# A change to a kernel

A Trainium2 kernel in Tile for eight cores. Each change is traced through the code before it is run; then its result is given, and at the end why.

## The inputs

From the reference program:

~~~python
kernel_name = 'mk_adj_preln_d2_adj_512_aa432c'
def setup_float32(seed: int = 0):
    np.random.seed(seed)
    _w = jnp.asarray
    def _rec_inputs():
        import jax
        import jax.numpy as jnp
        _gk = jax.random.key(0)
        x = -0.0003929 + 0.9999 * jax.random.normal(jax.random.fold_in(_gk, 1), (32, 512, 512), jnp.float32)
        _w = (1.0 + jnp.arange(512, dtype=jnp.float32)) ** -0.5
        _w = _w / _w.mean()
        _pij = jnp.clip(0.03125 * _w[:, None] * _w[None, :], 0.0, 1.0)
        _a = jax.random.uniform(jax.random.fold_in(_gk, 2), (32, 512, 512)) < _pij
        _a = jnp.logical_or(_a, jnp.eye(512, dtype=bool))
        _af = _a.astype(jnp.float32)
        _af = _af * jax.random.uniform(jax.random.fold_in(_gk, 3), (32, 512, 512), jnp.float32, 0.05, 1)
        adj = _af
        _nm = jnp.ones((32, 512), dtype=bool)
        nodemask = jnp.where(_nm, 1.0, 0.0).astype(jnp.float32)
        return x, adj, nodemask
    x, adj, nodemask = _rec_inputs()
    def _L0_gnn_setup():
        import jax, jax.numpy as jnp
        import numpy as np
        EPS = 1e-06
        key = jax.random.key(0)
        k1, k2, k3 = jax.random.split(key, 3)
        B, N, F, O = (8, 4096, 512, 512)
        x = jax.random.normal(k1, (B, N, F), dtype=jnp.float32)
        adj = jax.random.uniform(k2, (B, N, N), dtype=jnp.float32)
        W = jax.random.normal(k3, (O, 2 * F), dtype=jnp.float32) * (1.0 / np.sqrt(2 * F))
        return {'x': x, 'adj': adj, 'W': W}
    _L0_gnn_all = _L0_gnn_setup()
    _L0_gnn_in = {k: v for k, v in _L0_gnn_all.items() if k in ('W', )}
    del _L0_gnn_all
    def _L1_gnn_setup():
        import jax, jax.numpy as jnp
        import numpy as np
        B, N, IN_DIM, ATT_DIM = (2, 8192, 512, 512)
        key = jax.random.key(0)
        k1, k2, k3, k4 = jax.random.split(key, 4)
        X = jax.random.normal(k1, (B, N, IN_DIM), dtype=jnp.float32)
        adj = jax.random.uniform(k2, (B, N, N), dtype=jnp.float32)
        mask = jnp.ones((B, N), dtype=jnp.float32)
        Wqk = jax.random.normal(k3, (IN_DIM, 2 * ATT_DIM), dtype=jnp.float32) / np.sqrt(IN_DIM)
        Wv = jax.random.normal(k4, (IN_DIM, IN_DIM), dtype=jnp.float32) / np.sqrt(IN_DIM)
        return {'X': X, 'adj': adj, 'mask': mask, 'Wqk': Wqk, 'Wv': Wv}
    _L1_gnn_all = _L1_gnn_setup()
    _L1_gnn_in = {k: v for k, v in _L1_gnn_all.items() if k in ('Wqk', 'Wv', )}
    del _L1_gnn_all
    return {
        "x": x,
        "adj": adj,
        "nodemask": nodemask,
        "L0_gnn_W": _L0_gnn_in["W"],
        "L1_gnn_Wqk": _L1_gnn_in["Wqk"],
        "L1_gnn_Wv": _L1_gnn_in["Wv"],
    }
def setup_inputs():
    return {k: jnp.asarray(v).astype(jnp.bfloat16) for k, v in setup_float32(0).items()}
~~~

## The kernel

This version passes the check below.

~~~python
from concourse import bass, mybir
from concourse.masks import make_identity
from concourse.libnrt import PhysicalAddress, get_dma_mask_from_physical
from concourse.replica_groups import logical_to_physical_core_id
BF = mybir.dt.bfloat16
F32 = mybir.dt.float32
ACTF = mybir.ActivationFunctionType
ALU = mybir.AluOpType
NB = 4
C = 4
P = 128
N = 512
KB = 1024
HELD = 256
ALL = ("core_a", "core_b", "hbm")
def input_shard_spec():
    return {
        "x": (ALL, None, None),
        "adj": (ALL, None, None),
        "nodemask": (ALL, None),
    }
def _sender_masks(arm):
    base = arm.logical - arm.logical % 8
    root = logical_to_physical_core_id(base)
    masks = [get_dma_mask_from_physical(logical_to_physical_core_id(base + r), root) for r in range(8)]
    return PhysicalAddress.from_phys(root), masks
def kernel(tc, ins, outs):
    from contextlib import ExitStack
    with ExitStack() as ctx:
        _kernel(ctx, tc, ins, outs[0])
def _kernel(ctx, tc, ins, out):
    nc = tc.nc
    x, adj, nodemask = ins["x"], ins["adj"], ins["nodemask"]
    w0, wqk, wv = ins["L0_gnn_W"], ins["L1_gnn_Wqk"], ins["L1_gnn_Wv"]
    inv_scale = float(N) ** -0.5
    const = ctx.enter_context(tc.sbuf_pool(name="const", bufs=1))
    keep = ctx.enter_context(tc.sbuf_pool(name="keep", bufs=1))
    big = ctx.enter_context(tc.sbuf_pool(name="big", bufs=1))
    sm = ctx.enter_context(tc.sbuf_pool(name="sm", bufs=2))
    psum = ctx.enter_context(tc.psum_pool(name="ps", bufs=7))
    psmall = ctx.enter_context(tc.psum_pool(name="pss", bufs=1))
    pid = nc.sync.partition_id()
    is0 = pid == 0
    is0a = nc.scalar.partition_id() == 0
    Z = 56 * KB
    def early(shape, name, kb):
        return big.tile(shape, BF, name=name, offset=Z + kb * KB)
    w0t = early([P, 2 * C, N], "w0t", 0)
    wqkt = early([P, 2 * C, N], "wqkt", 8)
    xs = [early([P, C, N], f"x{b}", 16 + 4 * b) for b in range(NB)]
    ats = [keep.tile([P, C, N], BF, name=f"at{b}") for b in range(NB)]
    x1s = [keep.tile([P, C, N], BF, name=f"x1_{b}") for b in range(NB)]
    h1s = [keep.tile([P, C, N], BF, name=f"h1_{b}") for b in range(NB)]
    h1ts = [keep.tile([P, C * C, P], BF, name=f"h1t{b}") for b in range(NB)]
    wvs = const.tile([P, C, N], BF, name="wvs")
    m = const.tile([P, C, N], BF, name="m")
    maskr = const.tile([NB * C, P], BF, name="maskr")
    maskc = const.tile([P, NB * C], F32, name="maskc")
    nmask = const.tile([P, NB * C], F32, name="nmask")
    epsc = const.tile([P, 1], F32, name="epsc")
    nc.vector.memset(epsc[:], 1e-5)
    def dma_t(out_ap, in_ap):
        return nc.sync.dma_start_transpose(out=out_ap, in_=in_ap)
    def rows_of(t, b):
        return t[b].rearrange("(c p) f -> p c f", p=P)
    def load_x(b):
        return nc.sync.dma_start(out=xs[b][:], in_=rows_of(x, b))
    def load_adj(b):
        return nc.sync.dma_start(out=h1s[b][:], in_=rows_of(adj, b))
    for c, queue in enumerate([nc.sync, nc.scalar, nc.sync, nc.scalar]):
        queue.dma_start(out=xs[0][:, c, :], in_=rows_of(x, 0)[:, c, :])
    nc.scalar.dma_start(out=maskr[:], in_=nodemask[:, :].rearrange("b (c p) -> (b c) p", p=P))
    nc.scalar.preload_act_table_set("natural_log_exp_and_others")
    for d in (C, C + 2):
        dma_t(w0t[:, d : d + 2, :], w0[:, d * P : (d + 2) * P])
    for d in (0, 2):
        for k in (0, C):
            dma_t(wqkt[:, k + d : k + d + 2, :], wqk[:, (k + d) * P : (k + d + 2) * P])
        if d == 0:
            load_x(1)
    dma_t(w0t[:, :C, :], w0[:, :N])
    load_adj(1)
    dma_t(ats[0][:], adj[0])
    load_x(2)
    identb = const.tile([P, P], BF, name="identb")
    make_identity(nc, identb[:])
    identf = const.tile([P, P], F32, name="identf")
    make_identity(nc, identf[:])
    ones = const.tile([P, 1], BF, name="ones")
    nc.vector.memset(ones[:], 1.0)
    warm = const.tile([P, N], BF, name="warm")
    nc.vector.memset(warm[:], 0.0)
    pw = psum.tile([P, N], F32, name="pw", tag="mm")
    for _ in range(8):
        nc.tensor.matmul(pw[:], warm[:, :P], warm[:], start=True, stop=True)
    def in_order(insts):
        for a, b in zip(insts, insts[1:]):
            tc.add_manual_dep(
                b.ins, a.ins.name,
                mybir.DependencyInfo(mybir.DependencyClass.NoSync, mybir.DependencyReason.DATA), reason="in_order",
            )
    def row_stats(src, mv, chunks, after=None):
        for c in chunks:
            st = sm.tile([P, 6], F32, name="st", bufs=4)
            bn = nc.vector.bn_stats(out=st[:], in_=src[:, c, :])
            if c == 0 and after is not None:
                in_order([after, bn])
            nc.vector.bn_aggr(out=mv[:, c, :], in_=st[:])
    def center_relu(src, mv, dst, c):
        return nc.vector.tensor_scalar(
            out=dst[:, c, :], in0=src[:, c, :], scalar1=mv[:, c, 0:1], scalar2=0.0, op0=ALU.subtract, op1=ALU.max
        )
    def inv_std(mv, rs):
        ln = nc.scalar.activation(rs, mv[:, :, 1], ACTF.Ln, bias=epsc[:])
        return ln, nc.scalar.activation(rs, rs, ACTF.Exp, scale=-0.5)
    hts, rdegs, rs0s, rs1s = {}, {}, {}, {}
    def inv_deg(b, deg):
        rdeg = rdegs[b] = sm.tile([P, C], F32, name="rdeg")
        nc.vector.tensor_scalar(out=deg[:], in0=deg[:], scalar1=1e-6, scalar2=None, op0=ALU.max)
        nc.vector.reciprocal(rdeg[:], deg[:])
    def first_g():
        h = early([P, C, N], "h0", 32)
        ht = hts[0] = early([P, C * C, P], "ht0", 40)
        g = gs[0] = early([P, C, N], "g0", 48)
        mv = sm.tile([P, C, 2], F32, name="mv")
        rs = rs0s[0] = const.tile([P, C], F32, name="rs0")
        stats, aggrs, relus, copies = [], [], [], []
        for k in range(C):
            st = sm.tile([P, 6], F32, name="st", bufs=4)
            stats.append(nc.vector.bn_stats(out=st[:], in_=xs[0][:, k, :]))
            aggrs.append(nc.vector.bn_aggr(out=mv[:, k, :], in_=st[:]))
            relus.append(center_relu(xs[0], mv, h, k))
            pt = psum.tile([P, N], BF, name="pt0", tag="mm")
            for f in range(C):
                nc.tensor.transpose(pt[:, f * P : (f + 1) * P], h[:, k, f * P : (f + 1) * P], identb[:])
            copies.append(
                nc.scalar.copy(ht[:, k * C : (k + 1) * C, :], pt[:].rearrange("p (a b) -> p a b", a=C))
            )
            if k:
                g_chunk_mm(ht, k - 1)
        g_chunk_mm(ht, C - 1)
        ln, _ = inv_std(mv[:], rs[:])
        in_order(copies + [ln])
        order = stats[:1]
        for k in range(C):
            order += [aggrs[k]] + stats[k + 1 : k + 2] + [relus[k]]
        in_order(order)
        outs0 = [g_chunk_out(g, i, rs) for i in range(C)]
        in_order(outs0)
        return outs0[-1]
    def prep0(b, act_after=None, dve_after=None):
        h = early([P, C, N], f"h{b}", 32 + 4 * (b % 2))
        ht = hts[b] = early([P, C * C, P], f"ht{b}", 40 + 4 * (b % 2))
        mv = sm.tile([P, C, 2], F32, name="mv")
        rs = sm.tile([P, C], F32, name="rs")
        deg = sm.tile([P, C], F32, name="deg")
        row_stats(xs[b], mv, range(C), dve_after)
        ln, _ = inv_std(mv[:], rs[:])
        if act_after is not None:
            in_order([act_after, ln])
        for c in range(C):
            a = h1s[b][:, c, :]
            if b == 1 and c < 2:
                nc.vector.reduce_sum(out=deg[:, c : c + 1], in_=a, axis=mybir.AxisListType.X)
            else:
                nc.scalar.activation(a, a, ACTF.Copy, accum_out=deg[:, c : c + 1])
        inv_deg(b, deg)
        nc.vector.tensor_mul(rs[:], rs[:], deg[:])
        if b == 1:
            for c in range(C):
                center_relu(xs[b], mv, h, c)
                last = nc.vector.tensor_scalar_mul(h[:, c, :], h[:, c, :], rs[:, c : c + 1])
        else:
            nb = sm.tile([P, C], F32, name="nb")
            nc.vector.scalar_tensor_tensor(
                out=nb[:], in0=mv[:, :, 0], scalar=-1.0, in1=rs[:], op0=ALU.mult, op1=ALU.mult
            )
            for c in range(C):
                last = nc.scalar.activation(
                    h[:, c, :], xs[b][:, c, :], ACTF.Relu, bias=nb[:, c : c + 1], scale=rs[:, c : c + 1]
                )
        return last, dma_t(ht[:], h[:].rearrange("p c f -> p (c f)"))
    gs = {}
    pgs = {}
    def g_chunk_mm(ht, i):
        pg = pgs[i] = psum.tile([P, N], F32, name="pg", tag="mm")
        for f in range(C):
            nc.tensor.matmul(pg[:], ht[:, i * C + f, :], w0t[:, C + f, :], start=f == 0, stop=f == C - 1)
    def g_chunk_out(g, i, scale):
        return nc.scalar.activation(g[:, i, :], pgs[i][:], ACTF.Copy, scale=scale[:, i : i + 1])
    def layer0_g(b):
        g = gs[b] = early([P, C, N], f"g{b}", 48 + 4 * (b % 2))
        for i in range(C):
            g_chunk_mm(hts[b], i)
            g_chunk_out(g, i, rdegs[b])
    def layer0_first():
        at, ht, g = ats[0], hts[0], gs[0]
        x1 = x1s[0]
        for i in range(C):
            po = psum.tile([P, N], F32, name="po", tag="mm")
            for f in range(C):
                nc.tensor.matmul(po[:], ht[:, i * C + f, :], w0t[:, f, :], start=f == 0, stop=f == C - 1)
            nc.scalar.activation(x1[:, i, :], po[:], ACTF.Copy, scale=rs0s[0][:, i : i + 1])
        pd = psmall.tile([P, C], F32, name="pd", tag="small")
        for i in range(C):
            for j in range(C):
                nc.tensor.matmul(
                    pd[:, i : i + 1], at[:, j, i * P : (i + 1) * P], ones[:], start=j == 0, stop=j == C - 1
                )
        deg = sm.tile([P, C], F32, name="deg")
        nc.vector.tensor_copy(deg[:], pd[:])
        inv_deg(0, deg)
        for i in range(C):
            pa = psum.tile([P, N], F32, name="pa", tag="mm")
            for j in range(C):
                nc.tensor.matmul(
                    pa[:], at[:, j, i * P : (i + 1) * P], g[:, j, :], start=j == 0, stop=j == C - 1
                )
            y = sm.tile([P, N], BF, name="y")
            nc.vector.scalar_tensor_tensor(
                out=y[:], in0=pa[:], scalar=rdegs[0][:, i : i + 1], in1=x1[:, i, :], op0=ALU.mult, op1=ALU.add
            )
            nc.vector.tensor_scalar(out=x1[:, i, :], in0=y[:], scalar1=0.0, scalar2=None, op0=ALU.max)
            nc.gpsimd.tensor_add(x1[:, i, :], x1[:, i, :], xs[0][:, i, :])
    def layer0(b):
        at, ht, g = ats[b], hts[b], gs[b]
        for i in range(C):
            po = psum.tile([P, N], F32, name="po", tag="mm")
            for f in range(C):
                nc.tensor.matmul(po[:], ht[:, i * C + f, :], w0t[:, f, :], start=f == 0, stop=False)
            for j in range(C):
                nc.tensor.matmul(po[:], at[:, j, i * P : (i + 1) * P], g[:, j, :], start=False, stop=j == C - 1)
            y = sm.tile([P, N], BF, name="y")
            nc.scalar.activation(y[:], po[:], ACTF.Relu, scale=rdegs[b][:, i : i + 1])
            nc.vector.tensor_add(x1s[b][:, i, :], y[:], xs[b][:, i, :])
    def prep1(b):
        h1 = h1s[b]
        mv = sm.tile([P, C, 2], F32, name="mv")
        rs = rs1s[b] = const.tile([P, C], F32, name=f"rs1_{b}")
        mr = sm.tile([P, C], F32, name="mr")
        row_stats(x1s[b], mv, range(C))
        for c in range(C):
            center_relu(x1s[b], mv, h1, c)
        inv_std(mv[:], rs[:])
        nc.vector.tensor_mul(mr[:], maskc[:, b * C : (b + 1) * C], rs[:])
        dma_t(h1ts[b][:], h1[:].rearrange("p c f -> p (c f)"))
        for c in range(C):
            nc.gpsimd.tensor_scalar_mul(h1[:, c, :], h1[:, c, :], mr[:, c : c + 1])
    def setup_m():
        pqs = [psum.tile([P, N], F32, name="pq", tag="mm") for f in range(C)]
        for d in range(C):
            for f in range(C):
                nc.tensor.matmul(
                    pqs[f][:], wqkt[:, d, f * P : (f + 1) * P], wqkt[:, C + d, :], start=d == 0, stop=d == C - 1
                )
        for f in range(C):
            nc.scalar.copy(m[:, f, :], pqs[f][:])
    def setup_mask():
        pm = psmall.tile([P, NB * C], BF, name="pm", tag="small")
        nc.tensor.transpose(pm[:], maskr[:], identb[0 : NB * C, 0 : NB * C])
        nc.vector.tensor_copy(maskc[:], pm[:])
        nc.vector.tensor_scalar_mul(nmask[:], maskc[:], -inv_scale)
    sems_used = [0]
    def send(cc, b, i, cols):
        o = os[b]
        groups = [(1, 8)] if b < NB - 2 else [(1, 4), (4, 8)]
        sems = cc.sems[sems_used[0] : sems_used[0] + len(groups)]
        sem_first = sems_used[0] == 0
        sems_used[0] += len(groups)
        for arm in tc.SwitchCoreId([mybir.EngineType.Pool], n=128):
            root, masks = _sender_masks(arm)
            r = arm.logical % 8
            if r:
                sem = next(s for s, (lo, hi) in zip(sems, groups) if lo <= r < hi)
                cc.remote_dma(
                    recv[b][:, r - 1, i, cols], o[:, i, cols], remote_sem=sem, pid=root.pnc, routing_id=root.rid,
                    dma_engine_mask=masks[r],
                )
            else:
                if sem_first:
                    cc.wait_entry_barrier(synchronizes=[])
                for sem, (lo, hi) in zip(sems, groups):
                    cc.wait_inc(
                        sem, sum(k.bit_count() for k in masks[lo:hi]), acquire=[recv[b][:, lo - 1 : hi - 1, i, cols]]
                    )
        rows = slice(i * P, (i + 1) * P)
        nc.scalar.dma_start(out=out[b, rows, cols], in_=o[:, i, cols], cond=is0a)
        for lo, hi in groups:
            nc.sync.dma_start(
                out=out[NB * lo + b : NB * hi : NB, rows, cols].rearrange("r p f -> p r f"),
                in_=recv[b][:, lo - 1 : hi - 1, i, cols],
                cond=is0,
            )
    os = {}
    def layer1(b, cc, held):
        x1, at, h1, h1t = x1s[b], ats[b], h1s[b], h1ts[b]
        nm = sm.tile([P, C], F32, name="nm")
        nc.vector.tensor_mul(nm[:], nmask[:, b * C : (b + 1) * C], rs1s[b][:])
        w = sm.tile([P, C], F32, name="w")
        pr = psmall.tile([1, N], F32, name="pr", tag="small")
        mn = sm.tile([1, 1], F32, name="mn")
        def to_row(i):
            return nc.tensor.transpose(pr[:, i * P : (i + 1) * P], w[:, i : i + 1], identf[:])
        for i in range(C):
            rows = slice(i * P, (i + 1) * P)
            pt = psum.tile([P, N], F32, name="pt1", tag="mm")
            for f in range(C):
                nc.tensor.matmul(pt[:], h1t[:, i * C + f, :], m[:, f, :], start=f == 0, stop=f == C - 1)
            ts = sm.tile([P, N], F32, name="ts", tag="y0")
            nc.scalar.copy(ts[:], pt[:])
            if i:
                to_row(i - 1)
            pa = psum.tile([P, N], F32, name="pa1", tag="mm")
            for j in range(C):
                nc.tensor.matmul(pa[:], at[:, j, rows], h1[:, j, :], start=j == 0, stop=j == C - 1)
            junk = sm.tile([P, N], BF, name="junk", bufs=1)
            nc.vector.scalar_tensor_tensor(
                out=junk[:], in0=ts[:], scalar=nm[:, i : i + 1], in1=pa[:], op0=ALU.mult, op1=ALU.mult,
                accum_out=w[:, i : i + 1],
            )
        nc.vector.tensor_reduce(out=mn[:, 0:1], in_=pr[:, : (C - 1) * P], axis=mybir.AxisListType.X, op=ALU.min)
        p = sm.tile([P, C], F32, name="p")
        o = os[b] = keep.tile([P, C, N], BF, name="o", bufs=2)
        chain = []
        class VPart:
            def __init__(self, i, cols=slice(0, N)):
                self.i, self.cols, self.width = i, cols, cols.stop - cols.start
            def matmuls(self, fs):
                if fs[0] == 0:
                    self.pv = psum.tile([P, N], F32, name="pv", tag="mm")
                i = self.i
                return [
                    nc.tensor.matmul(
                        self.pv[:, : self.width], h1t[:, i * C + f, :], wvs[:, f, self.cols],
                        start=f == 0, stop=f == C - 1,
                    )
                    for f in fs
                ]
            def scaled(self):
                self.v = sm.tile([P, N], BF, name="vs", bufs=3)
                return nc.scalar.activation(
                    self.v[:, : self.width], self.pv[:, : self.width], ACTF.Copy,
                    scale=rs1s[b][:, self.i : self.i + 1],
                )
            def finish(self, p):
                i, cols = self.i, self.cols
                inst = nc.vector.scalar_tensor_tensor(
                    out=o[:, i, cols], in0=self.v[:, : self.width], scalar=p[:, i : i + 1], in1=x1[:, i, cols],
                    op0=ALU.mult, op1=ALU.add,
                )
                send(cc, b, i, cols)
                return inst
        every = range(C)
        parts = [VPart(i) for i in range(C - 1)] + [VPart(C - 1, slice(0, HELD))]
        v0, v1 = parts[:2]
        if held:
            chain += held.matmuls(every)
            held.scaled()
            chain += v0.matmuls(every[:2])
            rest = every[2:]
        else:
            chain += v0.matmuls(every[:3])
            rest = every[3:]
        chain.append(to_row(C - 1))
        mx = sm.tile([1, 1], F32, name="mx")
        last = sm.tile([1, P], F32, name="last")
        minimum = nc.vector.tensor_scalar(
            out=last[:], in0=pr[:, (C - 1) * P :], scalar1=0.0, scalar2=mn[:, 0:1], op0=ALU.add, op1=ALU.min,
            accum_out=mx[:],
        )
        e = sm.tile([1, N], BF, name="e", bufs=1)
        z = sm.tile([1, 1], F32, name="z")
        exp = nc.scalar.activation(e[:], pr[:], ACTF.Exp, bias=mx[:], scale=-1.0, accum_out=z[:])
        zr = sm.tile([1, 1], BF, name="zr")
        with nc.allow_low_precision("a factor of bf16 results"):
            nc.vector.reciprocal(zr[:], z[:])
        if held:
            in_order([minimum, held.finish(held.p)])
        chain += v0.matmuls(rest) + v1.matmuls(every)
        in_order([exp, v0.scaled()])
        if not held:
            chain += parts[2].matmuls(every[:1])
        pp = psmall.tile([P, C], F32, name="pp", tag="small")
        for i in range(C):
            chain.append(
                nc.tensor.matmul(pp[:, i : i + 1], e[:, i * P : (i + 1) * P], zr[:], start=True, stop=True)
            )
        v0.finish(pp)
        nc.vector.tensor_copy(p[:], pp[:])
        v1.scaled()
        v1.finish(p)
        for part in parts[2:]:
            done = part is parts[2] and not held
            chain += part.matmuls(every[1:] if done else every)
            part.scaled()
            part.finish(p)
        in_order(chain)
        held = VPart(C - 1, slice(HELD, N))
        held.p = p
        return held
    g0_done = first_g()
    setup_m()
    h1_done, h1_sent = prep0(1, act_after=g0_done)
    after_prep1 = tc.cur_priority
    load_adj(2)
    chain = [h1_sent, dma_t(ats[1][:], adj[1]), load_x(3), load_adj(3), dma_t(ats[2][:], adj[2])]
    layer0_first()
    after_first = tc.cur_priority
    layer0_g(1)
    with tc.high_priority(offset=tc.cur_priority - after_prep1):
        _, h2_sent = prep0(2, dve_after=h1_done)
    setup_mask()
    layer0(1)
    chain += [
        h2_sent,
        dma_t(ats[3][:], adj[3]),
        nc.sync.dma_start(out=wvs[:], in_=wv[:, :].rearrange("(c p) d -> p c d", p=P)),
    ]
    in_order(chain)
    layer0_g(2)
    prep1(0)
    with tc.high_priority(offset=tc.cur_priority - after_first):
        prep0(3)
    layer0(2)
    layer0_g(3)
    prep1(1)
    prep1(2)
    layer0(3)
    prep1(3)
    fence = const.tile([P, NB], BF, name="fence")
    for b in range(NB):
        nc.gpsimd.tensor_copy(fence[:, b : b + 1], h1ts[b][:, C * C - 1, P - 1 : P])
    recv = [big.tile([P, 7, C, N], BF, name=f"recv{b}", offset=28 * KB * b) for b in range(NB)]
    with tc.collective(
        replica_groups=[list(range(8))], shared_outs=[t[:] for t in recv], sems=6 * (C + 1)
    ) as cc:
        held = None
        for b in range(NB):
            held = layer1(b, cc, held)
        held.matmuls(range(C))
        held.scaled()
        held.finish(held.p)
~~~

## The check

Each version is built for the chip and then run in the instruction-level simulator with its race detector on. The run must end, and the outputs must be finite and agree with the reference within bounds. A version can fail by a data race, a semaphore race, a deadlock, NaN or inf, wrong values, a read of memory that it has not written, or a refusal by the build. The simulator fills memory that was never written with NaN and refuses most reads of bytes that still belong to an earlier tile. Tile gives a tile its slot at its first write; tiles of one tag take their slots in the order in which the code first writes them, while other ready work may be reordered; a deadlock over slots is found when the kernel is built.

## Change 1, to the kernel above

~~~diff
--- before.py
+++ after.py
@@ -99,10 +99,12 @@
                 b.ins, a.ins.name,
                 mybir.DependencyInfo(mybir.DependencyClass.NoSync, mybir.DependencyReason.DATA), reason="in_order",
             )
-    def row_stats(src, mv, chunks, after=None):
+    def row_stats(src, mv, chunks, after=None, name=None):
         for c in chunks:
             st = sm.tile([P, 6], F32, name="st", bufs=4)
             bn = nc.vector.bn_stats(out=st[:], in_=src[:, c, :])
+            if name:
+                note(name, bn)
             if c == 0 and after is not None:
                 in_order([after, bn])
             nc.vector.bn_aggr(out=mv[:, c, :], in_=st[:])
@@ -113,16 +115,20 @@
     def inv_std(mv, rs):
         ln = nc.scalar.activation(rs, mv[:, :, 1], ACTF.Ln, bias=epsc[:])
         return ln, nc.scalar.activation(rs, rs, ACTF.Exp, scale=-0.5)
+    steps = {}
+    def note(name, inst):
+        steps.setdefault(name, []).append(inst)
+        return inst
     hts, rdegs, rs0s, rs1s = {}, {}, {}, {}
     def inv_deg(b, deg):
-        rdeg = rdegs[b] = sm.tile([P, C], F32, name="rdeg")
-        nc.vector.tensor_scalar(out=deg[:], in0=deg[:], scalar1=1e-6, scalar2=None, op0=ALU.max)
-        nc.vector.reciprocal(rdeg[:], deg[:])
+        rdeg = rdegs[b] = sm.tile([P, C], F32, name="rdeg", bufs=4)
+        note(f"inv{b}", nc.vector.tensor_scalar(out=deg[:], in0=deg[:], scalar1=1e-6, scalar2=None, op0=ALU.max))
+        note(f"inv{b}", nc.vector.reciprocal(rdeg[:], deg[:]))
     def first_g():
         h = early([P, C, N], "h0", 32)
         ht = hts[0] = early([P, C * C, P], "ht0", 40)
         g = gs[0] = early([P, C, N], "g0", 48)
-        mv = sm.tile([P, C, 2], F32, name="mv")
+        mv = sm.tile([P, C, 2], F32, name="mv", bufs=4)
         rs = rs0s[0] = const.tile([P, C], F32, name="rs0")
         stats, aggrs, relus, copies = [], [], [], []
         for k in range(C):
@@ -151,9 +157,9 @@
     def prep0(b, act_after=None, dve_after=None):
         h = early([P, C, N], f"h{b}", 32 + 4 * (b % 2))
         ht = hts[b] = early([P, C * C, P], f"ht{b}", 40 + 4 * (b % 2))
-        mv = sm.tile([P, C, 2], F32, name="mv")
-        rs = sm.tile([P, C], F32, name="rs")
-        deg = sm.tile([P, C], F32, name="deg")
+        mv = sm.tile([P, C, 2], F32, name="mv", bufs=4)
+        rs = sm.tile([P, C], F32, name="rs", bufs=4)
+        deg = sm.tile([P, C], F32, name="deg", bufs=4)
         row_stats(xs[b], mv, range(C), dve_after)
         ln, _ = inv_std(mv[:], rs[:])
         if act_after is not None:
@@ -163,22 +169,24 @@
             if b == 1 and c < 2:
                 nc.vector.reduce_sum(out=deg[:, c : c + 1], in_=a, axis=mybir.AxisListType.X)
             else:
-                nc.scalar.activation(a, a, ACTF.Copy, accum_out=deg[:, c : c + 1])
+                note(f"deg{b}", nc.scalar.activation(a, a, ACTF.Copy, accum_out=deg[:, c : c + 1]))
         inv_deg(b, deg)
-        nc.vector.tensor_mul(rs[:], rs[:], deg[:])
+        note(f"inv{b}", nc.vector.tensor_mul(rs[:], rs[:], deg[:]))
         if b == 1:
             for c in range(C):
                 center_relu(xs[b], mv, h, c)
                 last = nc.vector.tensor_scalar_mul(h[:, c, :], h[:, c, :], rs[:, c : c + 1])
         else:
-            nb = sm.tile([P, C], F32, name="nb")
-            nc.vector.scalar_tensor_tensor(
+            nb = sm.tile([P, C], F32, name="nb", bufs=4)
+            negated = nc.vector.scalar_tensor_tensor(
                 out=nb[:], in0=mv[:, :, 0], scalar=-1.0, in1=rs[:], op0=ALU.mult, op1=ALU.mult
             )
+            note(f"inv{b}", negated)
             for c in range(C):
                 last = nc.scalar.activation(
                     h[:, c, :], xs[b][:, c, :], ACTF.Relu, bias=nb[:, c : c + 1], scale=rs[:, c : c + 1]
                 )
+                note(f"h{b}", last)
         return last, dma_t(ht[:], h[:].rearrange("p c f -> p (c f)"))
     gs = {}
     pgs = {}
@@ -192,7 +200,7 @@
         g = gs[b] = early([P, C, N], f"g{b}", 48 + 4 * (b % 2))
         for i in range(C):
             g_chunk_mm(hts[b], i)
-            g_chunk_out(g, i, rdegs[b])
+            note(f"g{b}", g_chunk_out(g, i, rdegs[b]))
     def layer0_first():
         at, ht, g = ats[0], hts[0], gs[0]
         x1 = x1s[0]
@@ -200,14 +208,14 @@
             po = psum.tile([P, N], F32, name="po", tag="mm")
             for f in range(C):
                 nc.tensor.matmul(po[:], ht[:, i * C + f, :], w0t[:, f, :], start=f == 0, stop=f == C - 1)
-            nc.scalar.activation(x1[:, i, :], po[:], ACTF.Copy, scale=rs0s[0][:, i : i + 1])
+            note("y0", nc.scalar.activation(x1[:, i, :], po[:], ACTF.Copy, scale=rs0s[0][:, i : i + 1]))
         pd = psmall.tile([P, C], F32, name="pd", tag="small")
         for i in range(C):
             for j in range(C):
                 nc.tensor.matmul(
                     pd[:, i : i + 1], at[:, j, i * P : (i + 1) * P], ones[:], start=j == 0, stop=j == C - 1
                 )
-        deg = sm.tile([P, C], F32, name="deg")
+        deg = sm.tile([P, C], F32, name="deg", bufs=4)
         nc.vector.tensor_copy(deg[:], pd[:])
         inv_deg(0, deg)
         for i in range(C):
@@ -217,10 +225,11 @@
                     pa[:], at[:, j, i * P : (i + 1) * P], g[:, j, :], start=j == 0, stop=j == C - 1
                 )
             y = sm.tile([P, N], BF, name="y")
-            nc.vector.scalar_tensor_tensor(
+            total = nc.vector.scalar_tensor_tensor(
                 out=y[:], in0=pa[:], scalar=rdegs[0][:, i : i + 1], in1=x1[:, i, :], op0=ALU.mult, op1=ALU.add
             )
-            nc.vector.tensor_scalar(out=x1[:, i, :], in0=y[:], scalar1=0.0, scalar2=None, op0=ALU.max)
+            note("sum0", total)
+            note("sum0", nc.vector.tensor_scalar(out=x1[:, i, :], in0=y[:], scalar1=0.0, scalar2=None, op0=ALU.max))
             nc.gpsimd.tensor_add(x1[:, i, :], x1[:, i, :], xs[0][:, i, :])
     def layer0(b):
         at, ht, g = ats[b], hts[b], gs[b]
@@ -231,14 +240,14 @@
             for j in range(C):
                 nc.tensor.matmul(po[:], at[:, j, i * P : (i + 1) * P], g[:, j, :], start=False, stop=j == C - 1)
             y = sm.tile([P, N], BF, name="y")
-            nc.scalar.activation(y[:], po[:], ACTF.Relu, scale=rdegs[b][:, i : i + 1])
+            note(f"y{b}", nc.scalar.activation(y[:], po[:], ACTF.Relu, scale=rdegs[b][:, i : i + 1]))
             nc.vector.tensor_add(x1s[b][:, i, :], y[:], xs[b][:, i, :])
     def prep1(b):
         h1 = h1s[b]
-        mv = sm.tile([P, C, 2], F32, name="mv")
+        mv = sm.tile([P, C, 2], F32, name="mv", bufs=4)
         rs = rs1s[b] = const.tile([P, C], F32, name=f"rs1_{b}")
-        mr = sm.tile([P, C], F32, name="mr")
-        row_stats(x1s[b], mv, range(C))
+        mr = sm.tile([P, C], F32, name="mr", bufs=4)
+        row_stats(x1s[b], mv, range(C), name=f"stats1_{b}")
         for c in range(C):
             center_relu(x1s[b], mv, h1, c)
         inv_std(mv[:], rs[:])
@@ -427,6 +436,13 @@
     prep1(2)
     layer0(3)
     prep1(3)
+    g1, g2, h2, h3, y1, y2 = (steps[k] for k in ("g1", "g2", "h2", "h3", "y1", "y2"))
+    in_order(
+        steps["y0"] + steps["deg2"] + [g1[0], g1[1], h2[0], g1[2], h2[1], g1[3], h2[2], h2[3]]
+        + y1[:1] + steps["deg3"][:2] + y1[1:2] + steps["deg3"][2:] + y1[2:]
+        + [g2[0], g2[1], h3[0], g2[2], h3[1], g2[3], h3[2], h3[3]] + y2
+    )
+    in_order(steps["inv0"] + steps["sum0"][:4] + steps["inv2"] + steps["sum0"][4:] + steps["stats1_0"])
     fence = const.tile([P, NB], BF, name="fence")
     for b in range(NB):
         nc.gpsimd.tensor_copy(fence[:, b : b + 1], h1ts[b][:, C * C - 1, P - 1 : P])
~~~

### Trace

**Step 1: hunks in diff order.**
1. `row_stats` takes `name` and records each `bn_stats`.
2. `steps` and `note` are added. `rdeg` goes to 4 buffers, and both instructions of `inv_deg` are recorded.
3. `mv` in `first_g` goes to 4 buffers.
4. In `prep0`, `mv`, `rs`, `deg` and `nb` go to 4. ScalarE degree sums, `tensor_mul`, `negated` and the Relu writes of `h` are recorded.
5. `layer0_g`, `layer0_first` and `layer0` record the PSUM evacuations of their `mm` tiles, and `deg` in `layer0_first` goes to 4.
6. In `prep1`, `mv` and `mr` go to 4, and the statistics are named `stats1_{b}`.
7. After `prep1(3)`, one ScalarE chain and one VectorE chain are added. No semaphore, PSUM tag, shape or index changes.

**Step 2: names and list lengths.** Is `note` defined before use? `row_stats` is defined above it, but its first call comes from `prep0(1)`, by which time `note` and `steps` exist. `first_g` does not call `row_stats`. Keys: `y0`, `g1`, `g2`, `h2`, `h3`, `y1`, `y2`, `deg2` and `deg3` get 4 entries each, because the `b == 1 and c < 2` branch spares b = 2 and 3. `inv0` gets 2 and `inv2` gets 4. `sum0` gets 8, two per `i`, so `sum0[:4]` is i = 0, 1. `stats1_0` gets 4. No index runs out, and no instruction appears twice in a chain.

**Step 3: space.** Per partition, with 32-byte rounding:
- `big`: `recv` 4 × 28672 = 114688; the early tiles end at 56 + 56 = 112 KiB, the same.
- `keep`: four families of 4 × 4096 = 65536, plus `o` 8192: 73728.
- `const`: `wvs` and `m` 8192, `maskr` 256, `maskc` and `nmask` 128, `epsc` 32, `identb` 256, `identf` 512, `ones` 32, `warm` 1024, `rs0` 32, four `rs1` 128, `fence` 32: 10624.
- `sm`: `st`, `rdeg`, `mv`, `rs`, `deg`, `nb`, `mr` 7 × 128 = 896; `nm`, `w`, `mn`, `p`, `mx`, `z`, `zr` 448; `y` 2048, `y0` 4096, `junk` 1024, `vs` 3072, `last` 1024, `e` 1024: 13632.

The total is 212672. The Trainium skill's SBUF page gives about 208 KiB after the descriptor scratch, that is about 212,800 usable. So about 150 bytes remain, where about 530 remained before. Six tags grew by 64 bytes each, 384 in all. It fits on this count; hidden builder constants are not in the printed lines.

All sites of each tag were changed together: `mv` at three sites, `deg` at two, the others at one.

**Step 4: can an edge point to a later-traced instruction?** `deg2[3] -> g1[0]` does, since `prep0(2)` is traced after `layer0_g(1)`. The scheduler runs on leaving the context, after all edges exist, so the question is whether the graph, with the waits for slots, has a cycle. `relus[k]` after `stats[k+1]` in `first_g` is the same kind of edge.

**Step 5: first stretch of both chains.** Does something in `y0`, `deg2` need anything behind it?
- `y0` needs `po` matmuls over `ht0`, `w0t`, and `rs0`; all earlier.
- `deg2` needs `load_adj(2)`, which is outside the sync chain and free, and the third `deg` tile. The order of that tag is prep0(1), layer0_first, prep0(2), prep0(3), so `tensor_copy(deg, pd)` comes first. That needs `at0`, `ones` and one `psmall` bank; nothing from `deg2`.
- `inv0` follows that copy. `sum0[0:4]` needs `pa` 0 and 1, `rdeg0`, and `x1` from `y0`.
- `inv2` needs `deg2` and the Ln/Exp of image 2, which are unchained and rest on `bn_stats` after `h1_done`.

So `inv2` waits on `deg2` and `sum0[3]`, both of which end in earlier work. No loop.

**Step 6: PSUM tag `mm`, 7 slots.** Number the tiles from `layer0_first`: `po` 0-3, `pa` 4-7, `pg` of image 1 8-11, `po` of image 1 12-15, `pg` of image 2 16-19, `po` of image 2 20-23. Tile 8 needs two earlier releases, tile 11 five, tile 12 six. `y0` frees four; `sum0[0]` and `sum0[2]` free two more before `inv2`. Tiles 6 and 7 wait for `sum0[4]` and `sum0[6]`, behind `inv2`, which needs no `pg`. Middle trip: `h2[0]` sits between `g1[1]` and `g1[2]` and needs `inv2` and the `h0` region; `h0` was last read by the transposes of `first_g`. Later: tile 16 needs ten releases, and the four `y0`, four `sum0` and four `g1` releases give twelve. The PE order never waits on a tile held by a later ScalarE entry.

**Step 7: tag `y`, 2 slots.** Four tiles come from `sum0`, then four from `y1`. `y1[0]` needs the tile of i = 2 released by `sum0[5]`, and i = 3 written by `sum0[6]`. Those need `inv2` and `pa` only, not `y1`. `y1[2]` needs the unchained `tensor_add` of `y1[0]`. Closed.

**Step 8: `deg3` among `y1`, `h3` among `g2`.** `deg3` reads `h1s[3]`, from `load_adj(3)`. The sync chain is `h1_sent`, `at1`, `load_x(3)`, `load_adj(3)`, `at2`, `h2_sent`, so that load waits only for `h1_sent`. The fourth `deg` slot is free.

`h3[0]` needs `rs` and `nb` of image 3, hence its statistics. Those `st` and `mv` tiles come in code order after those of `prep1(0)`, whose `bn_stats` now follow `sum0[7]`. Path: `h3[0]` <- statistics 3 <- `stats1_0` <- GpSimd add and `sum0[7]` <- `inv2` <- `deg2`. All ScalarE entries on it stand before `h3[0]`. The `st` slots are freed by unchained `bn_aggr`. The fifth `mv` tile needs a slot from `first_g`, long done.

`h3` overlays `h1`, whose reader `h1_sent` heads the sync chain. `g2` overlays `g0`, read by `pa`; `ht2` overlays `ht0`. `h2_sent` follows `h2[3]`, and `g2` needs `ht2` later. `y2` needs `at2` and `g2`. No return edge.

**Step 9: do NoSync edges lose a real wait?** Adjacent pairs such as `inv0[0] -> inv0[1]` on `deg` and `total -> tensor_scalar` on `y` also carry data. The Trainium skill's VectorE page warns that the drain does not make a same-engine read-after-write safe. The access history still tracks that dependence on its own; the helper only records an additional edge. The pair `stats[0] -> aggrs[0]` shows both kinds on one pair. Whether the edge could replace the tracked one is not printed.

**Step 10: values.** No operand, scale or index is altered. The four-deep tiles are written by the same instructions before the same readers. The chained instructions stay on one engine per chain: `y0`, `deg`, `g`, `h`, `y` on ScalarE; `inv`, `sum0`, `stats1_0` on VectorE.

**Step 11: weighing.** The riskiest place is the interleave `g2[1], h3[0], g2[2]`, which ties image 3's statistics behind `stats1_0`; the sequence `steps["inv0"] + steps["sum0"][:4] + steps["inv2"]` closes it, resting only on earlier ScalarE entries. The second risk is the small margin of space, about 150 bytes. The forecast is a pass, with a deadlock or refusal for space as the remaining chances.

Verdict before the run: it passes the check (chance of passing: 84 in 100).

### Result

The version passed the check.

## Why change 1 passed

A near version deadlocked:

~~~text
concourse.bass_interp.DeadlockException: Deadlock detected!
Tile rdeg_451 (needed by I-453, InstReciprocal from kernel.py::126) is waiting for a slot of tag 'rdeg' (without tag= or offset=, a tile's tag is its name) of pool 'sm' (bufs=2); all of that tag's slots are held by rdeg_303, rdeg_364.
Tile po_502 (needed by I-503, InstMatmult from kernel.py::239) is waiting for a slot of tag 'mm' of pool 'ps' (bufs=7); all of that tag's slots are held by pa_385, pa_394, pg_416, pg_422, po_466, po_478, po_490.
If the tiles on a line above must be live at the same time, raise bufs= for their tag or give some of them another tag.
[cut]
~~~

From that version to this one (the hunks that bear on the fault; 5 others are left out):

~~~diff
--- before.py
+++ after.py
@@ -122,5 +122,5 @@
     hts, rdegs, rs0s, rs1s = {}, {}, {}, {}
     def inv_deg(b, deg):
-        rdeg = rdegs[b] = sm.tile([P, C], F32, name="rdeg")
+        rdeg = rdegs[b] = sm.tile([P, C], F32, name="rdeg", bufs=4)
         note(f"inv{b}", nc.vector.tensor_scalar(out=deg[:], in0=deg[:], scalar1=1e-6, scalar2=None, op0=ALU.max))
         note(f"inv{b}", nc.vector.reciprocal(rdeg[:], deg[:]))
~~~

The easiest place to break is the slot that the `inv2` reciprocal writes. The new VectorE order is `steps["inv0"] + steps["sum0"][:4] + steps["inv2"] + steps["sum0"][4:]`, and `inv2` contains the first write of image 2's `rdeg`. By code order the `rdeg` tiles belong to images 1, 0, 2 and 3.

Image 0's `rdeg` is still read by `sum0[4]` and `sum0[6]`, both behind `inv2`. Image 1's is read through `g1[3]` and `y1[3]`. The ScalarE chain puts those behind `h2[0]`, which needs the `rs` and `nb` that `inv2` makes. So neither earlier tile can be released before `inv2`, and three must be live at once. The rule is the message's: tiles of one tag that must be live at the same time need as many `bufs`, or some of them another tag.

The line that keeps it right is `name="rdeg", bufs=4`. With `bufs=2` the message shows `rdeg_451` (image 2) waiting on `rdeg_303` and `rdeg_364`, which are images 1 and 0, the two whose `rdeg` the code writes before it. The `mm` line is a consequence: two `pa`, two `pg` and three `po` hold the seven slots, since `sum0[4:]`, `g1[2:]` and the `y1` entries after them stand behind the same reciprocal. Other depths for `rdeg` are not run. The unchanged kernel had two slots but no edge placing `inv2` before `sum0[4:]` or `h2` before `g1[2:]`.

On a chip. No chip run of this version is shown, and a pass in the simulator leaves that open.

The trace in hindsight. The forecast was right, but the deciding risk was never traced: Step 5 lists what `inv2` needs and omits the slot of `rdeg`. Steps 5 to 8 test `deg`, `mm`, `y`, `st` and `mv`, and rightly find no cycle in them.

Step 8: "that load waits only for `h1_sent`" is false; `at1` and `load_x(3)` also precede `load_adj(3)` in the sync chain. No cycle follows. Step 7's "need `inv2` and `pa` only" is also too narrow: `sum0[4]` and `sum0[6]` read `x1`, written by `y0`, and image 0's `rdeg` as well. Both are written earlier, so its conclusion stands.

Step 11: the chain "closes it, resting only on earlier ScalarE entries" is false. `inv2` also follows VectorE's `sum0[3]` and needs a third `rdeg` slot; the near version, whose printed difference leaves the chain alone, deadlocks on that slot.

Step 3's total, 212672 of about 212,800, recounts; the pass settles its doubt about space. Step 9 left open how added edges and tracked dependences combine; no simulated race resulted.

To carry over. When a change fixes an order within one engine, check for each instruction that first writes a pooled tile whether the last readers of that tag's earlier tiles are now ordered behind it. If they are, count the tiles live together against `bufs`.
